# A change to a kernel

A Trainium2 kernel in raw Bass. Each change is traced through the code before it is run; then its result is given, and at the end why.

## The inputs

From the reference program:

~~~python
kernel_name = 'mk_adaln_d2_jaxref_r4_bd8e20'
~~~

The reference program's inputs, by name, type and shape:

~~~text
L0_attn_x: float32 [4, 1024, 256]
L0_attn_Wq: float32 [256, 256]
L0_attn_bq: float32 [256]
L0_attn_Wk: float32 [256, 256]
L0_attn_bk: float32 [256]
L0_attn_Wv: float32 [256, 256]
L0_attn_bv: float32 [256]
L0_attn_Wbeta: float32 [16, 256]
L0_attn_bbeta: float32 [16]
L0_attn_Wo: float32 [256, 256]
L0_attn_bo: float32 [256]
L0_attn_wq_conv: float32 [256, 4]
L0_attn_bq_conv: float32 [256]
L0_attn_wk_conv: float32 [256, 4]
L0_attn_bk_conv: float32 [256]
L0_attn_wv_conv: float32 [256, 4]
L0_attn_bv_conv: float32 [256]
L0_attn_norm_w: float32 [16]
L0_ffn_router_w: float32 [256, 16]
L0_ffn_wg_r: float32 [16, 256, 64]
L0_ffn_wu_r: float32 [16, 256, 64]
L0_ffn_wd_r: float32 [16, 64, 256]
L0_ffn_wg_s: float32 [2, 256, 128]
L0_ffn_wu_s: float32 [2, 256, 128]
L0_ffn_wd_s: float32 [2, 128, 256]
L0_c: float32 [4, 256]
L0_wmod: float32 [256, 1536]
L1_attn_W_in: float32 [256, 256]
L1_attn_b_in: float32 [256]
L1_attn_W_qkva: float32 [2048, 256]
L1_attn_b_qkva: float32 [2048]
L1_attn_W_y: float32 [256, 512]
L1_attn_b_y: float32 [256]
L1_attn_W_out: float32 [256, 256]
L1_attn_b_out: float32 [256]
L1_attn_h0_re: float32 [8, 32, 32]
L1_attn_h0_im: float32 [8, 32, 32]
L1_ffn_uzman_embeddings: float32 [8, 256]
L1_ffn_W1: float32 [8, 256, 1024]
L1_ffn_b1: float32 [8, 1024]
L1_ffn_W2: float32 [8, 1024, 256]
L1_ffn_b2: float32 [8, 256]
L1_ffn_onbellek_durumu: float32 [8]
L1_c: float32 [4, 256]
L1_wmod: float32 [256, 1536]
~~~

## The kernel

This version passes the check below. Parts that the changes do not touch are left out, as marked.

~~~python
import itertools
from contextlib import ExitStack
import numpy as np
import concourse.bass as bass
from concourse import mybir
F32 = mybir.dt.float32
I32 = mybir.dt.int32
U32 = mybir.dt.uint32
ALU = mybir.AluOpType
ACT = mybir.ActivationFunctionType
AX = mybir.AxisListType
P = 128
# ... lines 13 to 15 left out
NSEG = L // SEG
# ... lines 17 to 46 left out
CH = 32
# ... lines 48 to 55 left out
    at = 0
# ... lines 57 to 64 left out
    at = 0
# ... lines 66 to 73 left out
class Signal:
    def __init__(self, handle, rest, nxt, pre):
        self.handle, self.rest, self.nxt, self.pre, self.count = handle, rest, nxt, pre, 0
    def base(self, seg):
        return self.rest * max(seg, 0) + self.nxt * min(max(seg + 1, 0), NSEG) + self.pre * min(max(seg - PRE, 0), NSEG)
def build(nc, ins, out):
    with ExitStack() as ctx:
# ... lines 81 to 98 left out
        before = sb("before", [P, P])
# ... lines 100 to 158 left out
        PX, _ = carve(13312, [P, KC, B, PAST + SEG])
# ... lines 160 to 163 left out
        EXP, _ = carve(0, [P, 4, KC, B, SEG])
        Q_next, _ = carve(0, [P, KC, B, SEG])
        XX, _ = carve(4096, [P, 2, NCH, H0, HD0])
        WT, _ = carve(6144, [P, KC, NCH, SEG])
# ... lines 168 to 173 left out
        Nsub, _ = carve(14000, [P, 2, CH, CH])
        sub_prod, _ = carve(16048, [P, 2, CH * CH])
        Usub, _ = carve(20480, [P, 2, CH, CH])
# ... lines 177 to 197 left out
        def level_table(hg, lev):
            n = NT >> lev
            if lev == LEVELS:
                return totals[:, hg]
            return TTs[hg] if lev == 0 else wides[hg][:, :, NT - 2 * n:NT - n]
        K2s = (K2a, xn[:, :, :].rearrange("p b d -> p (b d)").rearrange("p (r b t) -> p r b t", r=2, b=B))
        t1, o = carve(o, [P, 2, NT])
        t2, o = carve(o, [P, 2, NT])
        raws = [TTb[:, i] for i in range(HG)]
        u1, u2 = [hT[:, k].rearrange("p b t -> p (b t)").rearrange("p (r t) -> p r t", r=2) for k in range(KC)]
        score, o = carve(o, [P, HP, B, 2, SEG])
        scores = ([score[:, h] for h in range(HP)],
                  [ring[:, i, :].rearrange("p (b r t) -> p b r t", b=B, r=2) for i in (0, 1, 3, 4)])
        score_pairs = ([score[:, 2 * i:2 * i + 2] for i in range(2)],
                       [ring[:, 3 * i:3 * i + 2, :].rearrange("p h (b r t) -> p h b r t", b=B, r=2) for i in range(2)])
        nears = [v.rearrange("p (h b r t) -> p h b r t", h=HP, b=B, r=2)
                 for v in (h_tok[:, :, :].rearrange("p b d -> p (b d)"), y2_flat[:, 2 * NT:4 * NT])]
        first_raws = [score[:, :, :, :, SEG - BLK + i * BLK // 2:SEG - BLK + (i + 1) * BLK // 2] for i in range(HG)]
        Hx, o = carve(o, [P, B, 2, HP, 2 * HD1])
        KTs = [k2[:, :, :, :].rearrange("p r b t -> p (r b t)").rearrange("p (b r c) -> p b r c", b=B, r=2) for k2 in K2s]
        sqh, _ = carve(12288, [P, KC, B, SEG])
        rt, o = carve(19480, [P, 16, B, E1])
        rs, o = carve(o, [P, 24, B])
        o = 0
        w1, o = carve(o, [P, 2, 2, SLOT])
        w2, o = carve(o, [P, 2, 2, SLOT])
        b1, o = carve(o, [P, 2, HT1])
        b2, o = carve(o, [P, 2, D])
        h_rows, o = carve(o, [P, 2, 2, D])
        h_cols, o = carve(o, [P, 2, KC, T1])
        hid1, o = carve(o, [P, 2, HT1, T1])
        y_rows, o = carve(o, [P, 2, 2, D])
        plan, o = carve(o, [P, 8, TILES1 * E1])
        zeros, o = carve(o, [P, 2, D])
        x_of, o = carve(o, [P, 3, B, D])
        o = 0
        y_of, o = carve(o, [P, 3, 2, B, D])
        mixed, o = carve(o, [P, 3, B, D])
        banks_ = ctx.enter_context(nc.psum_tensor("banks", [P, 8, 512], F32))
        bank = [banks_[:, i, :] for i in range(8)]
        signals = []
        def signal(name, rest=0, nxt=0, pre=0):
            s = Signal(ctx.enter_context(nc.semaphore(name)), rest, nxt, pre)
            signals.append(s)
            return s
        tables_in = signal("tables_in")
        silu_done = signal("silu_done")
        mod_cols = signal("mod_cols")
        mod_rows = signal("mod_rows")
        mod_rows_taken = signal("mod_rows_taken")
        emb_sq = signal("emb_sq")
        emb_sum = signal("emb_sum")
        emb_root = signal("emb_root")
        started = signal("started")
        seg_open = signal("seg_open")
        x_in = signal("x_in", rest=16)
        x_next_in = signal("x_next_in", pre=16)
        x_out = signal("x_out", rest=16)
        ring_in = [signal(f"ring_in{i}", rest=16 * len(range(i, EXPERT_AT, SLOTS))) for i in range(SLOTS)]
        h_out = signal("h_out", rest=16 * 2 * B)
        n_out = signal("n_out", nxt=16)
        n_in = signal("n_in", nxt=32)
        u_out = signal("u_out", nxt=16)
        u_in = signal("u_in", nxt=64)
        dve_step = signal("dve_step", rest=222, nxt=13, pre=36)
        pre_var = signal("pre_var", pre=1)
        pre_rows = signal("pre_rows", pre=1)
        rank_read = signal("rank_read", rest=1)
        ln_var_ok = signal("ln_var_ok", rest=3)
        xn_ok = signal("xn_ok", rest=3)
        px_free = signal("px_free", pre=6)
        conv_ok = signal("conv_ok", pre=3)
        kp_ok = signal("kp_ok", pre=2)
        na_ok = signal("na_ok", nxt=16)
# ... lines 272 to 277 stand in the diff
        on_ok = signal("on_ok", nxt=2)
        logit_sub = signal("logit_sub", rest=1)
        comb_ok = signal("comb_ok", rest=1)
        comb_copied = signal("comb_copied", rest=1)
        hid0_ok = signal("hid0_ok", rest=10)
        res_taken = signal("res_taken")
        x_done = signal("x_done", rest=6)
        mag_ok = signal("mag_ok", rest=2)
        k_neg = signal("k_neg")
        v3_ok = signal("v3_ok", rest=4)
        a_ok = signal("a_ok", rest=16)
        q_ready = signal("q_ready", rest=16)
        q_neg = signal("q_neg", rest=2)
        masked = signal("masked", rest=10)
        block_ok = signal("block_ok", rest=10)
        state_ok = signal("state_ok", rest=2)
        hsq_ok = signal("hsq_ok", rest=1)
        rt_var = signal("rt_var", rest=1)
        rt_gap = signal("rt_gap", rest=1)
        hot_ok = signal("hot_ok", rest=1)
        pos_ok = signal("pos_ok", rest=1)
        h_tok_ok = signal("h_tok_ok", rest=2)
        ln_tr = signal("ln_tr", rest=3)
        pre_tr = signal("pre_tr", pre=2)
        proj = signal("proj", pre=6)
        k_tok_mm = signal("k_tok_mm", pre=2)
        v_tok_mm = signal("v_tok_mm", pre=2)
        beta_mm = signal("beta_mm", pre=1)
        nrm = signal("nrm", pre=2)
        kpT_mm = signal("kpT_mm", pre=2)
        gram_mm = signal("gram_mm", nxt=2)
        tx_mm = signal("tx_mm", nxt=1)
        wt_mm = signal("wt_mm", nxt=2)
        ws_mm = signal("ws_mm", nxt=8)
        su_mm = signal("su_mm", nxt=8)
        az_mm = signal("az_mm", nxt=1)
        ot_mm = signal("ot_mm", nxt=2)
        res = signal("res", rest=6)
        router = signal("router", rest=2)
        comb_tr = signal("comb_tr", rest=1)
        gate_mm = signal("gate_mm", rest=10)
        up_mm = signal("up_mm", rest=10)
        down0_used = signal("down0_used", rest=2)
        u_mm = signal("u_mm", rest=2)
        plane_mm = signal("plane_mm", rest=12)
        v_mm = signal("v_mm", rest=4)
        scored = signal("scored", rest=16)
        y_mm = signal("y_mm", rest=4)
        kt_mm = signal("kt_mm", rest=8)
        r_mm = signal("r_mm", rest=2)
        y3_mm = signal("y3_mm", rest=2)
        h_tok_mm = signal("h_tok_mm", rest=2)
        rank_mm = signal("rank_mm", rest=1)
        act_step = signal("act_step")
        pre_root = signal("pre_root", pre=1)
        pre_hT = signal("pre_hT", pre=1)
        k_root = signal("k_root", pre=1)
        q_root = signal("q_root", pre=1)
        ln_root = signal("ln_root", rest=3)
        hT_ok = signal("hT_ok", rest=3)
        px_ok = signal("px_ok", pre=6)
        beta_ok = signal("beta_ok", pre=1)
        sq_ok = signal("sq_ok", pre=4)
        par_ok = signal("par_ok", pre=4)
        k_tok_ok = signal("k_tok_ok", pre=2)
        v_tok_ok = signal("v_tok_ok", pre=2)
        kpT_ok = signal("kpT_ok", pre=2)
        root = signal("root", nxt=1)
        xx_ok = signal("xx_ok", nxt=4)
        wt_ok = signal("wt_ok", nxt=2)
        o_sq = signal("o_sq", nxt=2)
        ot_ok = signal("ot_ok", nxt=2)
        exp_ok = signal("exp_ok", rest=1)
        sg_ok = signal("sg_ok", rest=10)
        u_ok = signal("u_ok", rest=2)
        plane_ok = signal("plane_ok", rest=12)
        mag_root = signal("mag_root", rest=2)
        hx_ok = signal("hx_ok", rest=16)
        laid = signal("laid", rest=4)
        laid_middle = signal("laid_middle", rest=2)
        y2_ok = signal("y2_ok", rest=4)
        kt_ok = signal("kt_ok", rest=8)
        y3_ok = signal("y3_ok", rest=2)
        rt_root = signal("rt_root", rest=1)
        rt_exp = signal("rt_exp", rest=1)
        zeroed = signal("zeroed", rest=6)
        k_ready = signal("k_ready", rest=14)
        numbered = signal("numbered")
        plan_ok = signal("plan_ok")
        spots_ok = signal("spots_ok")
        zero_out = signal("zero_out")
        w1_in = [signal(f"w1_in{i}") for i in range(2)]
        w2_in = [signal(f"w2_in{i}") for i in range(2)]
        rows_in = [signal(f"rows_in{i}") for i in range(2)]
        y_out = [signal(f"y_out{i}") for i in range(2)]
        turned = signal("turned")
        cols_ok = signal("cols_ok")
        h1_mm = signal("h1_mm")
        hid1_ok = signal("hid1_ok")
        down_mm = signal("down_mm")
        y_ok = signal("y_ok")
        y_back = [signal(f"y_back{i}") for i in range(3)]
        x_back = [signal(f"x_back{i}") for i in range(3)]
        mixed_ok = signal("mixed_ok")
        mixed_out = [signal(f"mixed_out{i}") for i in range(3)]
        last = {}
        def up(s, who=None):
            s.count += 1
# ... lines 386 to 391 stand in the diff
        def counted(seg, mine):
            for s in mine:
                assert s.count == s.base(seg + 1)
        def turns(turn):
            for seg in range(PRE, NSEG):
                turn(seg, seg >= 0, -1 <= seg < NSEG - 1, seg + 2 < NSEG)
        n_d = nc.dram_tensor("n_d", (NCH, CH, H0 * B, CH), F32, kind="Internal").ap()
        u_d = nc.dram_tensor("u_d", (2, H0 * B, 2, CH, CH), F32, kind="Internal").ap()
        h_d = nc.dram_tensor("h_d", (E1 * REGION + T1, D), F32, kind="Internal").ap()
        y_d = nc.dram_tensor("y_d", (TILES1 * T1, D), F32, kind="Internal").ap()
        x_d = nc.dram_tensor("x_d", (NSEG, P, B, D), F32, kind="Internal").ap()
        x_seg = ins["x"].rearrange("b (s p) d -> s p b d", p=SEG)
        out_seg = out.rearrange("b (s p) d -> s p b d", p=SEG)
        block = ctx.enter_context(nc.Block())
        TABLES = [(w_qkv, "w_qkv"), (w_beta, "w_beta"), (w_o, "w_o"), (w_router, "w_router"), (w_in, "w_in"),
                  (w_out, "w_out"), (w_emb, "w_emb"),
                  (cols, "cols"), (c_cols, "c_cols")]
        wmod = [arena[:, 12288 + i * KC * 1536:12288 + (i + 1) * KC * 1536].rearrange("p (k n) -> p k n", k=KC)
                for i in range(2)]
        masks = arena[:, 9216:9216 + LEVELS * 64]
        apart = arena[:, 4608:4608 + P].bitcast(I32)
        counting = arena[:, 5120:5120 + TILES1].bitcast(I32)
        @block.sync
        def _(sp):
            for t, name in TABLES:
                sp.dma_start(t[:], ins[name]).then_inc(tables_in.handle, 16)
            sp.dma_start(rows[:, :], ins["rows"].partition_broadcast(P)).then_inc(tables_in.handle, 16)
            m0, m1 = CONSTS["masks"][0], CONSTS["sel"][0]
            sp.dma_start(consts[:, 0:m0], ins["consts"][:, 0:m0]).then_inc(tables_in.handle, 16)
            sp.dma_start(consts[:, m0:], ins["consts"][:, m1:]).then_inc(tables_in.handle, 16)
            sp.dma_start(masks, ins["consts"][:, m0:m1]).then_inc(tables_in.handle, 16)
            for i in range(2):
                sp.dma_start(wmod[i], ins["wmod"][i]).then_inc(tables_in.handle, 16)
            for g in range(HG):
                for b in range(B):
                    sp.dma_start(H3[:, g, b, 1:3], ins["h0"][:, g]).then_inc(tables_in.handle, 16)
            def turn(seg, rest, nxt, pre):
                def at(s, k):
                    return s.handle, s.base(seg) + k
                if seg == PRE:
                    sp.wait_ge(started.handle, 4)
                    sp.sem_inc(seg_open.handle, 1)
                def load_next():
                    sp.dma_start(X_next, x_seg[seg + 2:seg + 3].rearrange("a p b d -> (a p) b d")).then_inc(*up16(x_next_in))
                if pre and not rest:
                    if nxt:
                        sp.wait_ge(pre_tr.handle, pre_tr.base(seg - 1) + KC)
                    load_next()
                def load(n):
                    if n >= SLOTS:
                        was = n - SLOTS
                        if was < DOWN0_AT:
                            free = at(up_mm, 2 * was + 2)
                        elif was < V_AT:
                            d = was - DOWN0_AT
                            free = at(down0_used, d + 1) if d + 1 < len(DOWN0) else at(res, 4)
                        elif was < QKA_AT:
                            free = at(v_mm, B)
                        elif was < Y_AT:
                            free = at(plane_mm, 4 * (was - QKA_AT + 1))
                        else:
                            free = at(y3_mm, KC)
                        sp.wait_ge(*free)
                    sp.dma_start(ring[:, n % SLOTS, :], ins["w_ring"][n]).then_inc(*up16(ring_in[n % SLOTS]))
                if rest:
                    here = x_seg[seg:seg + 1]
                    sp.wait_ge(x_out.handle, x_out.base(seg))
                    if seg > 0:
                        sp.wait_ge(xn_ok.handle, xn_ok.base(seg - 1) + 3)
                    sp.dma_start(X[:, :, :], here.rearrange("a p b d -> (a p) b d")).then_inc(*up16(x_in))
                    for n in range(SLOTS):
                        load(n)
                if nxt:
                    sp.wait_ge(*at(na_ok, 16))
                    sp.dma_start(n_d.rearrange("c s g t -> (c s) (g t)"),
                                 NA[:, 0].rearrange("p h b t -> p (h b t)")).then_inc(*up16(n_out))
                    sp.wait_ge(*at(n_out, 16))
                    for half in range(2):
                        src = n_d[2 * half:2 * half + 2].rearrange("c s g t -> g (c s) t")
                        sp.dma_start(Nsub[64 * half:64 * half + 64].rearrange("p c s t -> p (c s) t"), src)\
# ... lines 472 to 475 left out
                if nxt:
                    sp.wait_ge(*at(sub_ok, 1))
                    sp.dma_start(u_d.rearrange("a g c s t -> (a g) (c s t)"),
                                 Usub.rearrange("p c s t -> p (c s t)")).then_inc(*up16(u_out))
# ... lines 480 to 550 left out
        def _(act):
# ... lines 552 to 559 left out
            act.sem_inc(started.handle, 1)
            def turn(seg, rest, nxt, pre):
                def at(s, k):
                    return s.handle, s.base(seg) + k
                def settle():
                    s = last[me]
                    act.wait_ge(s.handle, s.count)
# ... lines 567 to 840 left out
                act.sem_inc(started.handle, 1)
# ... lines 842 to 853 left out
        def _(dve):
# ... lines 855 to 863 left out
            once(dve.memset(Usub, 0.0))
            once(dve.memset(Usub.rearrange("p c s t -> p c (s t)")[:, :, 0:CH * CH:CH + 1], 1.0))
# ... lines 866 to 873 left out
            dve.tensor_tensor(c_wide, c_wide, silu_c[:, :, :, :].rearrange("p a k b -> p (a k b)").unsqueeze(2)
                              .to_broadcast([P, 2 * KC * B, P]), ALU.mult).then_inc(emb_sq.handle, 1)
# ... lines 876 to 884 left out
            dve.sem_inc(mod_cols.handle, 1)
# ... lines 886 to 892 left out
                once(dve.scalar_tensor_tensor(g, half_t, -1.0, g, ALU.add, ALU.mult))
            for n in range(NCH):
                blk = slice(BLK * n, BLK * n + BLK)
                once(dve.tensor_copy(near_masks[blk, 0:BLK], ident[blk, blk]))
                once(dve.tensor_copy(near_masks[blk, BLK:].rearrange("p (l j) -> p l j", l=INNER),
                                     masks.rearrange("p (l j) -> p l j", l=LEVELS)
                                     [blk, 0:INNER, BLK // 2 * n:BLK // 2 * n + BLK // 2]))
            dve.wait_ge(numbered.handle, 2)
            once(dve.tensor_scalar(before[:, :], apart, 0.0, None, ALU.is_gt))
            once(dve.tensor_copy(tile_no[:, :], counting))
            once(dve.tensor_scalar(region[:, :], tile_no[:, 0:E1], float(REGION), None, ALU.mult))
            once(dve.tensor_scalar(step16[:, :], tile_no[:, 0:16], float(T1), None, ALU.mult))
            dve.wait_ge(numbered.handle, 2 + NCH)
            once(dve.tensor_scalar(causal[:, 0], near[:, :], 0.0, -1.0, ALU.is_lt, ALU.mult))
            once(dve.tensor_scalar(causal[:, 1], near[:, :], 0.0, None, ALU.is_ge))
            for e in range(2):
                once(dve.tensor_reduce(parity[:, e:e + 1], const("ones16")[:, HD0 * e:P:2 * HD0], AX.X, ALU.add))
            once(dve.tensor_copy(bb_wide[:, :], col("bbeta")[0:H0].to_broadcast([H0, P])))
            for k in range(KC):
                once(dve.tensor_scalar(w_o[:, k], w_o[:, k], col("norm_w"), None, ALU.mult))
            once(dve.tensor_copy(next_row[:, :], region[:, :]))
            dve.sem_inc(started.handle, 1)
            def turn(seg, rest, nxt, pre):
                def at(s, k):
                    return s.handle, s.base(seg) + k
                def settle():
                    s = last[me]
                    dve.wait_ge(s.handle, s.count)
                def step(ins_):
                    ins_.then_inc(*up(dve_step, me))
                    settle()
                def norm_sums(rows_, ready):
                    if me in last:
                        settle()
                    for b in range(B):
                        ins_ = dve.bn_stats(ln_stats[:, b, :], rows_[:, b, :])
                    step(ins_)
                    for b in range(B):
                        ins_ = dve.bn_aggr(ln_mv[:, b, :], ln_stats[:, b, :])
                    step(ins_)
                    dve.tensor_scalar(ln_var[:, :], ln_mv[:, :, 1], 1e-5, None, ALU.add).then_inc(*up(ready, me))
                def norm_rows(rows_, out_, done):
                    step(dve.reciprocal(ln_rstd[:, :], ln_std[:, :]))
                    for b in range(B):
                        ins_ = dve.tensor_scalar(out_[:, b, :], rows_[:, b, :], ln_mv[:, b, 0:1], ln_rstd[:, b:b + 1],
                                                 ALU.subtract, ALU.mult)
                    ins_.then_inc(*up(done, me))
                def layer_norm(n):
                    norm_sums(X, ln_var_ok)
                    dve.wait_ge(*at(ln_root, n + 1))
                    norm_rows(X, xn, xn_ok)
                def next_norm():
                    dve.wait_ge(*at(x_next_in, 16))
                    norm_sums(X_next, pre_var)
                    dve.wait_ge(*at(pre_root, 1))
                    norm_rows(X_next, X_next, pre_rows)
                def residual(n, banks, blk, which, bias):
                    for j in range(2):
                        two = slice(2 * j, 2 * j + 2)
                        dve.wait_ge(*at(res, 2 * n + j + 1))
                        y = bank[banks[j]][:, :].rearrange("p (b d) -> p b d", b=2)
                        g = gates[:, blk, which, two]
                        if bias is None:
                            step(dve.tensor_tensor(xn[:, two], y, g, ALU.mult))
                        else:
                            step(dve.tensor_tensor(xn[:, two], y, row(bias).unsqueeze(1).to_broadcast([P, 2, D]),
                                                   ALU.add))
                            step(dve.tensor_tensor(xn[:, two], xn[:, two], g, ALU.mult))
                        dve.tensor_tensor(X[:, two], X[:, two], xn[:, two], ALU.add).then_inc(*up(x_done, me))
                if seg == PRE:
                    dve.wait_ge(seg_open.handle, 1)
                def flat4(v):
                    return v.rearrange("p k b h -> p (k b h)")
                def substitute(first, end):
# ... lines 967 to 973 stand in the diff
                    q = slice(CH * c, CH * c + CH)
                    for k in range(KC):
                        dve.wait_ge(*at(ws_mm, KC * c + k + 1))
                        dve.tensor_tensor(Zc[q, k].rearrange("p j (h e) -> p j h e", e=HD0),
                                          XX[q, 0, :, k * HC:(k + 1) * HC],
                                          bank[6 + k][q, :].rearrange("p (j h e) -> p j h e", j=NCH, e=HD0), ALU.subtract)\
                           .then_inc(*up(z_ok, me))
                def chunk_state(c):
                    for k in range(KC):
                        dve.wait_ge(*at(su_mm, KC * c + k + 1))
                        step(dve.tensor_tensor(S_add[:, k], bank[6 + k][:, :].rearrange("p (b j) -> p b j", b=B),
                                               const("ones16").unsqueeze(1).to_broadcast([P, B, P]), ALU.mult))
                        dve.tensor_tensor(S0[:, k], S0[:, k], S_add[:, k], ALU.add).then_inc(*up(s_ok, me))
                def conv(i, first, end):
                    z = CONV_ORDER[i]
                    y = (Kc, Q_next, Vc)[z]
                    if first == 0:
                        for k in range(KC):
                            ins_ = dve.tensor_copy(PX[:, k, :, 0:PAST], past[:, z * KC + k])
                        step(ins_)
                    else:
                        settle()
                    for tap in range(first, end):
                        out_ = Qc if z == 1 and tap == TAPS - 1 else y
                        for k in range(KC):
                            n = z * KC + k
                            if tap == 0:
                                dve.wait_ge(*at(px_ok, i * KC + k + 1))
                                ins_ = dve.tensor_scalar(y[:, k], PX[:, k, :, 0:SEG], col("w_conv", 4 * n),
                                                         col("bqkv_conv", n), ALU.mult, ALU.add)
                            else:
                                dve.wait_ge(dve_step.handle, dve_step.count - 1)
                                ins_ = dve.scalar_tensor_tensor(out_[:, k], PX[:, k, :, tap:tap + SEG],
                                                                col("w_conv", 4 * n + tap), y[:, k], ALU.mult, ALU.add)
                            ins_.then_inc(*up(dve_step, me))
                    if end == TAPS:
                        settle()
                        for k in range(KC):
                            dve.tensor_copy(past[:, z * KC + k], PX[:, k, :, SEG:]).then_inc(*up(px_free, me))
                        dve.sem_inc(*up(conv_ok))
                def scaled_keys():
                    dve.wait_ge(*at(k_root, 1))
                    rk = flat4(norms[:, 0])
                    step(dve.tensor_scalar(rk, rk, 1e-6, None, ALU.add))
                    step(dve.reciprocal(rk, rk))
                    dve.wait_ge(*at(beta_ok, 1))
                    step(dve.tensor_tensor(flat4(beta_n[:, :, :, :]), rk, rk, ALU.mult))
                    step(dve.tensor_tensor(flat4(beta_n[:, :, :, :]), flat4(beta_n[:, :, :, :]), flat4(beta_t[:, :, :, :]),
                                           ALU.mult))
                    dve.wait_ge(*at(k_tok_ok, 2))
                    for k in range(KC):
                        dve.tensor_tensor(Kp[:, k].rearrange("p b (h d) -> p b h d", d=HD0),
                                          VK[:, 1, :, k * P:(k + 1) * P].rearrange("p b (h d) -> p b h d", d=HD0),
                                          beta_n[:, k].unsqueeze(3).to_broadcast([P, B, HC, HD0]), ALU.mult)\
                           .then_inc(*up(kp_ok, me))
                def query_norms():
                    dve.wait_ge(*at(q_root, 1))
                    rq = flat4(norms[:, 1])
                    step(dve.tensor_scalar(rq, flat4(q_norm[:, :, :, :]), 1e-6, None, ALU.add))
                    step(dve.reciprocal(rq, rq))
                def masked_gram(k):
                    for g in range(4):
                        dve.wait_ge(*at(gram_mm, k + 1))
                        for x in range(2):
                            dve.tensor_tensor(NA[:, x, k * HC + 2 * g:k * HC + 2 * g + 2],
                                              bank[GRAM_BANKS[k][g]][:, :]
                                              .rearrange("p (b x e t) -> p x e b t", b=B, x=2, e=2)[:, x],
                                              causal[:, x].unsqueeze(1).unsqueeze(1).to_broadcast([P, 2, B, CH]), ALU.mult)\
                               .then_inc(*up(na_ok, me))
                def delta_out():
                    dve.wait_ge(*at(o_sq, KC))
                    rq = flat4(norms[:, 1])
                    total, var, root_, f = [flat4(o_sum[:, i]) for i in range(4)]
                    step(dve.tensor_reduce(total, Osq.rearrange("p k b h e -> p (k b h) e"), AX.X, ALU.add))
# ... lines 1048 to 1053 left out
                    for k in range(KC):
                        dve.tensor_tensor(On[:, k].rearrange("p b h e -> p (b h) e"),
                                          bank[4 + k][:, :].rearrange("p (g e) -> p g e", e=HD0),
                                          o_sum[:, 3, k].rearrange("p b h -> p (b h)").unsqueeze(2)
                                          .to_broadcast([P, B * HC, HD0]), ALU.mult).then_inc(*up(on_ok, me))
# ... lines 1059 to 1069 left out
                if rest:
                    def wide(v, n):
                        return v.unsqueeze(2).to_broadcast([P, B, n])
                    def pick(best, hot, scores, tie, rev, s1, s2, m):
# ... lines 1074 to 1081 left out
                        step(dve.tensor_tensor(s2, s1, rev.unsqueeze(1).to_broadcast([P, B, n]), ALU.mult))
# ... lines 1083 to 1128 left out
                    if nxt:
                        substitute(SUB_STEPS[-1], CH)
                        dve.sem_inc(*up(sub_ok))
                    flat = "p r b t -> p r (b t)"
                    def twice(v):
                        return v.unsqueeze(1).to_broadcast([P, 2, v.shape[-1]])
                    def take_scores(hg, k):
# ... lines 1136 to 1140 left out
                        if k == 0:
                            dve.copy_predicated(
                                near_score.rearrange("p h b r t -> p h (b r) t"),
                                near_masks[:, 0:BLK].bitcast(I32).unsqueeze(1).unsqueeze(1).to_broadcast([P, HP, 2 * B, BLK]),
                                banks_[:, 4 * hg:4 * hg + HP, 0:2 * B * BLK].rearrange("p h (g t) -> p h g t", g=2 * B))\
                                .then_inc(*up(masked, me))
                        elif k == 1:
                            dve.wait_ge(*at(block_ok, hg + 1))
                            dve.copy_predicated(
                                near_score.rearrange("p h b r (j two) -> p (h b r) j two", two=2)[:, :, :, 1],
                                allow.rearrange("p n m -> p (n m)").unsqueeze(1).to_broadcast([P, HP * 2 * B, width]),
                                first_raws[hg].rearrange("p h b r t -> p (h b r) t")).then_inc(*up(masked, me))
                        else:
                            dve.wait_ge(*at(block_ok, 2 * (k - 1) + hg + 1))
                            dve.copy_predicated(
                                near_score.rearrange("p h b r (n two m) -> p (h b r) n two m", two=2, m=m)[:, :, :, 1],
                                allow.unsqueeze(1).to_broadcast([P, HP * 2 * B, width // m, m]),
                                raws[hg].rearrange("p (g n m) -> p g n m", n=width // m, m=m)).then_inc(*up(masked, me))
                    def state_step(hg):
                        total = level_table(hg, LEVELS)
                        dve.wait_ge(*at(r_mm, hg + 1))
                        settle()
# ... lines 1163 to 1174 left out
                    for hg in range(HG):
# ... lines 1176 to 1178 left out
                        settle()
                        step(dve.tensor_tensor(t1[:, :, :], a2, a2, ALU.mult))
                        dve.tensor_tensor(t1[:, 0], t1[:, 0], t1[:, 1], ALU.add).then_inc(*up(mag_ok, me))
                        settle()
# ... lines 1183 to 1187 left out
                        settle()
                    for hg in range(HG):
# ... lines 1190 to 1199 left out
                        settle()
                    for lev, hg in itertools.product(range(LEVELS), range(HG)):
# ... lines 1202 to 1210 left out
                        def over(v):
                            return v.unsqueeze(1).unsqueeze(3).to_broadcast([P, 2, B * nb, m])
# ... lines 1213 to 1228 left out
                        settle()
# ... lines 1230 to 1236 left out
                        settle()
# ... lines 1238 to 1243 left out
                elif nxt:
# ... lines 1245 to 1247 left out
                    dve.sem_inc(*up(sub_ok))
# ... lines 1249 to 1288 left out
                if rest:
# ... lines 1290 to 1294 left out
                    step(dve.tensor_tensor(rt[:, 5], sim, emb_rnorm[:, :].unsqueeze(1).to_broadcast([P, B, E1]), ALU.mult))
                    step(dve.tensor_tensor(rt[:, 5], rt[:, 5], wide(rs[:, 5], E1), ALU.mult))
                    step(dve.tensor_scalar(rt[:, 6], row("cache").unsqueeze(1).to_broadcast([P, B, E1]), 0.1, None,
# ... lines 1298 to 1308 left out
                    dve.sem_inc(*up(hot_ok))
# ... lines 1310 to 1314 left out
                if rest:
                    dve.wait_ge(*at(rank_mm, 1))
                    ranks = rt[:, 14:16].rearrange("p a b e -> p (a b e)")[:, 0:(B + 1) * E1]
                    settle()
                    dve.tensor_copy(ranks, bank[1][:, 0:(B + 1) * E1]).then_inc(*up(rank_read, me))
                    settle()
                    step(dve.tensor_tensor(rt[:, 12], ranks[:, 0:B * E1].rearrange("p (b e) -> p b e", b=B),
                                           next_row[:, :].unsqueeze(1).to_broadcast([P, B, E1]), ALU.add))
# ... lines 1323 to 1339 left out
                settle()
# ... lines 1341 to 1344 left out
                dve.sem_inc(started.handle, 1)
# ... lines 1346 to 1354 left out
            count, tiles, end = plan[:, 1, 0:E1], plan[:, 1, E1:2 * E1], plan[:, 1, 2 * E1:3 * E1]
# ... lines 1356 to 1358 left out
            plan_step(dve.tensor_tensor(count, next_row[:, :], region[:, :], ALU.subtract))
            over = wide[:, 0:E1 * 16].rearrange("p (e j) -> p e j", e=E1)
            plan_step(dve.tensor_tensor(over, count.unsqueeze(2).to_broadcast([P, E1, 16]),
                                        step16[:, :].unsqueeze(1).to_broadcast([P, E1, 16]), ALU.is_gt))
# ... lines 1363 to 1365 left out
            plan_step(dve.tensor_tensor(ends, tile_no[:, 0:E1].unsqueeze(1).to_broadcast([P, E1, E1]),
                                        tile_no[:, 0:E1].unsqueeze(2).to_broadcast([P, E1, E1]), ALU.is_le))
            plan_step(dve.tensor_tensor(upto, ends,
                                        tiles.unsqueeze(1).to_broadcast([P, E1, E1]), ALU.mult))
            plan_step(dve.tensor_reduce(end, upto, AX.X, ALU.add))
            done_ = wide.rearrange("p (i e) -> p i e", e=E1)
            plan_step(dve.tensor_tensor(done_, tile_no[:, :].unsqueeze(2).to_broadcast([P, TILES1, E1]),
                                        end.unsqueeze(1).to_broadcast([P, TILES1, E1]), ALU.is_ge))
            plan_step(dve.tensor_reduce(expert, done_, AX.X, ALU.add))
            plan_step(dve.tensor_tensor(done_, done_, tiles.unsqueeze(1).to_broadcast([P, TILES1, E1]), ALU.mult))
            plan_step(dve.tensor_reduce(first, done_, AX.X, ALU.add))
            plan_step(dve.tensor_scalar(dummy, expert, float(E1), None, ALU.is_ge))
            plan_step(dve.tensor_tensor(local, tile_no[:, :], first, ALU.subtract))
            plan_step(dve.scalar_tensor_tensor(local, dummy, 1.0, local, ALU.is_lt, ALU.mult))
            plan_step(dve.tensor_scalar(h_row, expert, float(REGION), None, ALU.mult))
            plan_step(dve.scalar_tensor_tensor(h_row, local, float(T1), h_row, ALU.mult, ALU.add))
            plan_step(dve.tensor_scalar(safe, expert, float(E1 - 1), None, ALU.min))
            plan_step(dve.tensor_copy(plan_i[0:1, 0], safe[0:1]))
            plan_step(dve.tensor_copy(plan_i[0:1, 1], h_row[0:1]))
            dve.tensor_copy(pad_i[0:1, :], next_row[0:1, :]).then_inc(*up(plan_ok))
            plan_step(dve.tensor_tensor(shift, end, tiles, ALU.subtract))
            plan_step(dve.scalar_tensor_tensor(shift, shift, float(T1), region[:, :], ALU.mult, ALU.subtract))
            plan_step(dve.tensor_tensor(jump[:, 1:], shift[:, 1:], shift[:, 0:E1 - 1], ALU.subtract))
            spots = where[:, :, :, :].rearrange("p s k b -> p (s k b)")
            moved, part = plan[:, 3, 0:NSEG * 2 * B], plan[:, 4, 0:NSEG * 2 * B]
            plan_step(dve.tensor_copy(moved, spots))
            for e in range(1, E1):
                plan_step(dve.tensor_scalar(part, spots, float(REGION * e), jump[:, e:e + 1], ALU.is_ge, ALU.mult))
                plan_step(dve.tensor_tensor(moved, moved, part, ALU.add))
            dve.tensor_copy(y_at[:, :, :, :].rearrange("p s k b -> p (s k b)"), moved).then_inc(*up(spots_ok))
            def columns(i):
                dve.wait_ge(turned.handle, i + 1)
                if i >= 2:
                    dve.wait_ge(h1_mm.handle, 4 * (i - 1))
                dve.tensor_copy(h_cols[:, i % 2].rearrange("p k t -> p (k t)"), bank[6 + i % 2][:, :]).then_inc(*up(cols_ok))
            for i in range(2):
                columns(i)
            for i in range(TILES1):
                if i + 2 < TILES1:
                    columns(i + 2)
                dve.wait_ge(down_mm.handle, i + 1)
                if i >= 2:
                    dve.wait_ge(y_out[i % 2].handle, 16 * (i // 2))
                dve.tensor_tensor(y_rows[:, i % 2], bank[4 + i % 2][:, :].rearrange("p (j d) -> p j d", j=2),
                                  b2[:, i % 2].unsqueeze(1).to_broadcast([P, 2, D]), ALU.add).then_inc(*up(y_ok))
            for s in range(NSEG):
                dve.wait_ge(y_back[s % 3].handle, 16 * 2 * B * (s // 3 + 1))
                if s >= 3:
                    dve.wait_ge(mixed_out[s % 3].handle, 16 * (s // 3))
                m = mixed[:, s % 3]
                for b in range(B):
                    ins_ = dve.tensor_scalar(m[:, b], y_of[:, s % 3, 0, b], share[:, s, 0, b:b + 1], None, ALU.mult)
                plan_step(ins_)
                for b in range(B):
                    ins_ = dve.scalar_tensor_tensor(m[:, b], y_of[:, s % 3, 1, b], share[:, s, 1, b:b + 1], m[:, b],
                                                    ALU.mult, ALU.add)
                plan_step(ins_)
                plan_step(dve.tensor_tensor(m, m, gates[:, 1, 1], ALU.mult))
                dve.wait_ge(x_back[s % 3].handle, 16 * (s // 3 + 1))
                dve.tensor_tensor(m, m, x_of[:, s % 3], ALU.add).then_inc(*up(mixed_ok))
        @block.gpsimd
        def _(pool):
            me = "pool"
            pool.iota(apart, [[1, P]], base=0, channel_multiplier=-1).then_inc(numbered.handle, 1)
            pool.iota(counting, [[1, TILES1]], base=0, channel_multiplier=0).then_inc(numbered.handle, 1)
            for c in range(NCH):
                pool.wait_ge(numbered.handle, 2 + c)
                pool.iota(near[CH * c:CH * c + CH, :], [[1, CH]], base=0, channel_multiplier=-1).then_inc(numbered.handle, 1)
            pool.sem_inc(started.handle, 1)
            def turn(seg, rest, nxt, pre):
                def at(s, k):
                    return s.handle, s.base(seg) + k
                def settle():
                    s = last[me]
                    pool.wait_ge(s.handle, s.count)
                if nxt:
# ... lines 1442 to 1453 stand in the diff
                    pool.memset(Hx[:, :, :, :, :].rearrange("p b r h j -> p (b r h j)"), 0.0).then_inc(*up(zeroed, me))
                    for near_score in nears[1:]:
                        pool.memset(near_score.rearrange("p h b r t -> p (h b r t)"), 0.0).then_inc(*up(zeroed, me))
                    pool.memset(score[:, :, :, :, :].rearrange("p h b r t -> p (h b r t)"), 0.0).then_inc(*up(zeroed, me))
                    pool.wait_ge(*at(plane_mm, 6 * HG))
                    pool.wait_ge(*at(v_mm, B))
                    for pair in score_pairs[1]:
                        pool.memset(pair.rearrange("p h b r t -> p h (b r t)"), 0.0).then_inc(*up(zeroed, me))
                    settle()
                    pool.wait_ge(*at(h_tok_ok, 2))
                    pool.wait_ge(*at(pos_ok, 1))
                    for k in range(2):
                        for b in range(B):
                            spot = bass.IndirectOffsetOnAxis(ap=pos_now[:, k * B + b:k * B + b + 1], axis=0)
                            pool.indirect_dma_start(out=h_d, out_offset=spot, in_=h_tok[:, b, :], in_offset=None)\
                                .then_inc(h_out.handle, 16)
                    pool.wait_ge(h_out.handle, h_out.base(seg + 1))
                else:
                    pool.wait_ge(seg_open.handle, 1)
                if me in last:
                    settle()
                counted(seg, [zeroed, sub_mul])
                pool.sem_inc(started.handle, 1)
            turns(turn)
            pool.wait_ge(spots_ok.handle, 1)
            for s in range(2):
                pool.wait_ge(y_out[s].handle, 16 * len(range(s, TILES1, 2)))
            for s in range(NSEG):
                if s >= 3:
                    pool.wait_ge(mixed_ok.handle, s - 2)
                for k in range(2):
                    for b in range(B):
                        spot = bass.IndirectOffsetOnAxis(ap=y_at[:, s, k, b:b + 1], axis=0)
                        pool.indirect_dma_start(out=y_of[:, s % 3, k, b], out_offset=None, in_=y_d, in_offset=spot)\
                            .then_inc(*up16(y_back[s % 3]))
        @block.tensor
        def _(pe):
            NTAB = 16 * (len(TABLES) + 6 + HG * B)
            mm = pe.matmul
            pe.wait_ge(tables_in.handle, NTAB)
            pe.wait_ge(emb_sq.handle, 2)
            esq = arena[:, 4096:4096 + KC * E1].rearrange("p (k e) -> p k e", k=KC)
            for k in range(KC):
                i_ = mm(bank[1][:, 0:E1], const("ones"), esq[:, k], start=(k == 0), stop=(k == KC - 1))
            i_.then_inc(emb_sum.handle, 1)
            for blk in range(2):
                for w, src in enumerate((0, 1, 3, 4)):
                    for kc in range(KC):
                        at_ = ((blk * 4 + w) * KC + kc) * B
                        for k in range(KC):
                            i_ = mm(bank[0][:, at_:at_ + B], wmod[blk][:, k, src * D + kc * P:src * D + kc * P + P],
                                    silu_c[:, blk, k, :], start=(k == 0), stop=(k == KC - 1))
            i_.then_inc(mod_cols.handle, 1)
            pe.wait_ge(mod_cols.handle, 2)
            c_wide = arena[:, 0:2 * KC * B * P].rearrange("p (a k b j) -> p a k b j", a=2, k=KC, b=B)
            for i in range(8):
                blk, g = i // 4, (i // 2) % 2
                for j in range(2):
                    b = 2 * (i % 2) + j
                    for k in range(KC):
                        src = (2 + 3 * g) * D
                        i_ = mm(bank[i][:, j * D:(j + 1) * D], c_wide[:, blk, k, b], wmod[blk][:, k, src:src + D],
                                start=(k == 0), stop=(k == KC - 1))
                i_.then_inc(mod_rows.handle, 1)
            pe.sem_inc(started.handle, 1)
            def turn(seg, rest, nxt, pre):
                def at(s, k):
                    return s.handle, s.base(seg) + k
                def rhs(t, k):
                    return t[:, k].rearrange("p b t -> p (b t)")
                def was(s, k):
                    return s.handle, s.base(seg - 1) + k
                def turn_rows(n, base=0):
                    pe.wait_ge(*at(xn_ok, n + 1))
# ... lines 1528 to 1970 left out
                pe.sem_inc(started.handle, 1)
# ... lines 1972 to 2100 left out
~~~

## The check

Each version is built for the chip and then run in the instruction-level simulator with its race detector on. The run must end, and the outputs must be finite and agree with the reference within bounds. A version can fail by a data race, a semaphore race, a deadlock, NaN or inf, wrong values, a read of memory that it has not written, or a refusal by the build. The simulator fills memory that was never written with NaN and refuses most reads of bytes that still belong to an earlier tile.

## Change 1, to the kernel above

~~~diff
--- before.py
+++ after.py
@@ -272,6 +272,7 @@
         sub_ok = signal("sub_ok", nxt=1)
         sub_mul = signal("sub_mul", nxt=62)
         sub_sum = signal("sub_sum", nxt=62)
+        own_mul = signal("own_mul")
         z_ok = signal("z_ok", nxt=8)
         s_ok = signal("s_ok", nxt=8)
         o_var = signal("o_var", nxt=1)
@@ -386,6 +387,10 @@
             if who is not None:
                 last[who] = s
             return s.handle, 1
+        def up2(s, who):
+            s.count += 2
+            last[who] = s
+            return s.handle, 2
         def up16(s):
             s.count += 16
             return s.handle, 16
@@ -967,7 +972,14 @@
                     for t in range(first, end):
                         for c in range(2):
                             part = sub_prod[:, c, 0:t * t].rearrange("p (j s) -> p j s", s=t)
-                            dve.wait_ge(*at(sub_mul, 2 * (t - 1) + c + 1))
+                            if c and not rest:
+                                settle()
+                                dve.tensor_tensor(part, Usub[:, c, 0:t, 0:t],
+                                                  Nsub[:, c, t, 0:t].unsqueeze(1).to_broadcast([P, t, t]), ALU.mult)\
+                                    .then_inc(*up(own_mul, me))
+                                settle()
+                            else:
+                                dve.wait_ge(*at(sub_mul, 2 * (t - 1) + (c + 1 if rest else 2)))
                             dve.tensor_reduce(Usub[:, c, 0:t, t], part, AX.X, ALU.add).then_inc(*up(sub_sum, me))
                     settle()
                 def chunk_rows(c):
@@ -1442,12 +1454,13 @@
                     pool.wait_ge(*at(n_in, n_in.nxt))
                     for t in range(1, CH):
                         for c in range(2):
-                            if t > 1:
+                            if t > 1 and (rest or not c):
                                 pool.wait_ge(*at(sub_sum, 2 * (t - 2) + c + 1))
                             part = sub_prod[:, c, 0:t * t].rearrange("p (j s) -> p j s", s=t)
-                            pool.tensor_tensor(part, Usub[:, c, 0:t, 0:t],
-                                               Nsub[:, c, t, 0:t].unsqueeze(1).to_broadcast([P, t, t]), ALU.mult)\
-                                .then_inc(*up(sub_mul, me))
+                            if rest or not c:
+                                pool.tensor_tensor(part, Usub[:, c, 0:t, 0:t],
+                                                   Nsub[:, c, t, 0:t].unsqueeze(1).to_broadcast([P, t, t]), ALU.mult)\
+                                    .then_inc(*(up(sub_mul, me) if rest else up2(sub_mul, me)))
                 if rest:
                     pool.wait_ge(*(at(sub_ok, 1) if nxt else at(ln_var_ok, 2)))
                     pool.memset(nears[0].rearrange("p h b r t -> p (h b r t)"), 0.0).then_inc(*up(zeroed, me))
~~~

### Trace

**Step 1. The hunks.**
- Signals: `own_mul = signal("own_mul")` is one new semaphore with rest, nxt and pre all 0.
- Helpers: `up2` adds 2 to a count, sets `last[who]`, and returns an increment of 2.
- DVE `substitute`: when `c and not rest`, DVE multiplies into `sub_prod[:, 1]` itself, with `settle()` on both sides. Otherwise it waits on `sub_mul` at `2*(t-1)+(c+1 if rest else 2)`.
- Pool loop: when not `rest`, c=1 loses its wait and its multiply, and c=0 increments `sub_mul` by 2.

**Step 2. Which turns change.** `turns` passes rest = `seg >= 0` and nxt = `-1 <= seg < NSEG - 1`. The pool loop runs under `if nxt:`, so nxt without rest means seg = -1 only. With rest true, every new expression reduces to the old one: wait `2*(t-1)+c+1`, `up(sub_mul, me)`, and both c values on Pool. Only turn -1 differs.

**Step 3. Counts of sub_mul.** In turn -1 Pool makes 31 multiplies (t = 1 to 31), each adding 2, for a total of 62. `counted(seg, [zeroed, sub_mul])` compares with base(0) = 62*min(1, NSEG) = 62, so it agrees. The base for turn -1 is 0. DVE's c=0 waits are 2 at t=1, 4 at t=2, 32 at t=16 and 62 at t=31. Pool's value after multiply t is 2t. Each wait is met exactly by its own multiply and not by the one before, which leaves 2t-2. Turn 0 then starts at base 62 with single increments.

**Step 4. Counts of sub_sum.** DVE still increments once for each of the 62 reduces, so `nxt=62` holds. Pool's c=0 wait is `2*(t-2)+1`: 1 at t=2, 29 at t=16, 59 at t=31. Reduce (t-1, c=0) is number 2(t-2)+1, so that wait names the reduce that wrote column t-1 of `Usub[:, 0]` and last read `sub_prod[:, 0]`. Both the read-after-write and the overwrite are ordered.

**Step 5. Can the two engines block each other?** At t=1 Pool waits only for `n_in`, multiplies, and gives 2. DVE reduces c=0 (sub_sum 1), which frees Pool for t=2, while DVE does its own c=1 and reaches sub_sum 2. DVE at t=2 needs 4, and Pool's need was already met. The last pair is Pool needing 59 and DVE needing 62. No wait points forward in this ladder.

**Step 6. Who orders DVE's new read of Nsub?** `Nsub` is written by DMA, and the printed DVE loop has no wait on `n_in`. Is `Nsub[:, 1, t, 0:t]` read too early? In each t, c=0 comes first and waits for `sub_mul` 2t. Pool gives that only after `pool.wait_ge(*at(n_in, n_in.nxt))`, the full 32 of two DMAs. The Trainium skill's DMA page states that the full increment means the data has landed. The chain DMA, n_in, Pool multiply, sub_mul, DVE covers both c planes, since the DMAs write `"p c s t -> p (c s) t"` over both halves.

**Step 7. New read of Usub[:, 1, 0:t, 0:t].** The identity comes from the two startup `once(...)` writes, and column t-1 from DVE's reduce (t-1, c=1). The VectorE page warns that DRAIN does not make a same-engine read-after-write safe, so a semaphore is needed. Before the multiply, `settle()` waits on the last signal, which is `sub_sum` raised by reduce (t, c=0), count 2t-1. That count cannot be reached unless reduce (t-1, c=1), number 2t-2, has also incremented. At t=2 the wait is 3, which includes reduce (1, 1).

**Step 8. Writes and reads of sub_prod[:, 1].** The multiply overwrites what reduce (t-1, c=1) read, and the same settle closes that. The reduce that follows reads the product; the second `settle()` waits on `own_mul` at its running count, 1 at t=1, 16 at t=16, 31 at t=31. `own_mul` has base 0 and is used only through its absolute count, so no base arithmetic applies. DVE is its only incrementer and its only waiter in the printed code.

**Step 9. Does the arena region remain guarded for DVE's first write?** `sub_prod` spans 16048 to 18096. An earlier user of those bytes had to be finished before Pool wrote both planes after `n_in`. DVE's first write follows Pool's t=1 multiply, so it inherits the same wait through `sub_mul` 2.

**Step 10. The handover to turn 0.** Pool in turn 0 writes `sub_prod[:, 1]`, which DVE wrote and read in turn -1. Pool first waits for n_in of turn 0, whose DMA follows `n_out`, which follows `na_ok` 16 from DVE's `masked_gram`. DVE reached those after the final `settle()` of turn -1's `substitute`. The SP output of `Usub` still waits for `sub_ok`, incremented after that settle. All reads of `Usub[:, 1]` by the own multiplies have ended by then.

**Step 11. Concurrent accesses.** While DVE works on c=1, Pool may be multiplying t+1 on c=0. The planes of `Usub`, `sub_prod` and `Nsub` are disjoint in writes. The shared port pair causes blocking only, not a wrong result.

**Step 12. Operand legality.** DVE takes two fp32 SBUF inputs starting at partition 0, the same quadrant, with three dimensions and a zero-step broadcast. At t=31 `part` is 961 of 1024 elements. There is no PSUM operand.

**Step 13. The increment of 2.** Is `then_inc(handle, 2)` on a Pool tensor_tensor accepted? The Trainium skill's overview lists compute semaphores as incrementing by 1 and DMA ones by 16. The printed compute instructions elsewhere all use 1. Whether this is a builder refusal or a convention is not settled by that line; the API takes the amount as an argument. This remains an open risk of refusal. If accepted, step 3 shows that the arithmetic is right.

**Step 14. Other checks.** DVE's `dve_step` constant `nxt=13` is untouched, because the multiplies use `own_mul`. The signals number around 150 against the 256 on the core, of which some are reserved. Any later use of the `signals` list, and lines 1245 to 1247 with DVE's call in turn -1, are left out. Whatever range that call has, c=0 precedes c=1 in each t.

**Step 15. Weighing.** Memory order, counts and progress all close. The riskiest new access is DVE's read of `Nsub[:, 1]`, closed by the c=0 wait on `sub_mul` after Pool's `n_in` wait. The only remaining doubt is the increment of 2, which would fail as a build refusal. The forecast is a pass.

Verdict before the run: it passes the check (chance of passing: 85 in 100).

### Result

The version passed the check. It also gave the right result on a Trainium2 chip.

## Why change 1 passed

A near version failed with a semaphore race:

~~~text
SemaphoreRace: DVE (I-6791) waits for semaphore $134 sub_mul >= 1, which can be met by Pool (I-14921) (incremented it to 1) and also by Pool (I-14922) (incremented it to 2): on hardware the wait may pass after either.
~~~

From that version to this one:

~~~diff
--- before.py
+++ after.py
@@ -388,4 +388,8 @@
                 last[who] = s
             return s.handle, 1
+        def up2(s, who):
+            s.count += 2
+            last[who] = s
+            return s.handle, 2
         def up16(s):
             s.count += 16
@@ -976,5 +980,5 @@
                                 settle()
                             else:
-                                dve.wait_ge(*at(sub_mul, 2 * (t - 1) + c + 1))
+                                dve.wait_ge(*at(sub_mul, 2 * (t - 1) + (c + 1 if rest else 2)))
                             dve.tensor_reduce(Usub[:, c, 0:t, t], part, AX.X, ALU.add).then_inc(*up(sub_sum, me))
                     settle()
@@ -1454,10 +1458,8 @@
                                 pool.wait_ge(*at(sub_sum, 2 * (t - 2) + c + 1))
                             part = sub_prod[:, c, 0:t * t].rearrange("p (j s) -> p j s", s=t)
-                            if c and not rest:
-                                pool.sem_inc(*up(sub_mul))
-                            else:
+                            if rest or not c:
                                 pool.tensor_tensor(part, Usub[:, c, 0:t, 0:t],
                                                    Nsub[:, c, t, 0:t].unsqueeze(1).to_broadcast([P, t, t]), ALU.mult)\
-                                    .then_inc(*up(sub_mul, me))
+                                    .then_inc(*(up(sub_mul, me) if rest else up2(sub_mul, me)))
                 if rest:
                     pool.wait_ge(*(at(sub_ok, 1) if nxt else at(ln_var_ok, 2)))
~~~

The easiest place to break was the turn with nxt but not rest, where Pool makes one multiply per t while `sub_mul` must still grow by 2. Here the same compute instruction carries both counts, `up2(sub_mul, me)`, and DVE waits for `2 * (t - 1) + 2`, so only multiply t can satisfy it. Multiply t+1 cannot run early: Pool first waits on `sub_sum` for DVE's c=0 reduce of t.

The near version split the two counts. The multiply raised `sub_mul` by 1, then a bare `pool.sem_inc(*up(sub_mul))` supplied the second, and DVE waited for `2 * (t - 1) + c + 1`, which is 1 at t=1. The message names that pair: I-14921 and I-14922 can each meet `>= 1`. The Trainium skill's PSUM page says that a sequencer instruction waits only for earlier instructions to be dispatched, so its increment may fire while the engine still works. DVE could then reduce `sub_prod[:, 0]` too soon; that harm on a chip is likely, not run.

DVE's own c=1 product is guarded by the two `settle()` calls, the second on `own_mul`. The deciding rule comes from the message, with the mechanism from that page.

The trace in hindsight. The forecast was right. Step 3 decided it: after multiply t the count is 2t, the multiply before leaves 2t-2, and DVE waits for 2t, with a total of 62. Steps 4 and 5 show that Pool cannot run ahead. Steps 1, 3 and 13 show that both counts ride on one Pool instruction, but the trace did not say why that matters: the near version put the second count on a separate `sem_inc`.

Step 13's doubt is settled: the build accepted an increment of 2 on a Pool `tensor_tensor`, and the chip gave the right result. Step 9 inferred the earlier protection of the bytes of `sub_prod` without a printed line, and step 14 left DVE's omitted call open.

To carry over. When one engine instruction is removed but its semaphore count must be kept, check that the same completing engine instruction carries both counts, or that the wait asks for the combined value, or that a separate `sem_inc` is ordered after the increments the wait counts or after the wait itself, since a `sem_inc` ordered after neither may fire first and meet a wait for less.
